# A change to a kernel

A Trainium2 kernel in raw Bass. Each change is traced through the code before it is run; then its result is given, and at the end why.

## The inputs

From the reference program:

~~~python
kernel_name = 'mk_seq_preln_d1_jaxref_r4_85541d'
_drawn_inputs = setup_inputs
def setup_inputs(seed: int=0):
    np.random.seed(seed)
    _w = jnp.asarray
    def _L0_attn_setup():
        import jax, jax.numpy as jnp
        import numpy as np
        B, T, D, H = (64, 128, 256, 256)
        key = jax.random.key(seed)
        k1, k2, k3 = jax.random.split(key, 3)
        scale = 0.02
        return {'x': jax.random.normal(k1, (B, T, D), dtype=jnp.float32), 'Wi': jax.random.normal(k2, (H, D), dtype=jnp.float32) * scale, 'bi': jnp.zeros((H,), dtype=jnp.float32), 'Wh': jax.random.normal(k3, (H, H), dtype=jnp.float32) * scale, 'bh': jnp.zeros((H,), dtype=jnp.float32)}
    _L0_attn_in = _L0_attn_setup()
    def _L0_ffn_setup():
        import jax, jax.numpy as jnp
        import numpy as np
        B, T, D = (4, 512, 256)
        H, DH, E, SEL = (8, 64, 5, 2)
        def _topk_mask(logits, k):
            _, idx = jax.lax.top_k(logits, k)
            return jnp.sum(jax.nn.one_hot(idx, logits.shape[-1], dtype=logits.dtype), axis=-2)
        key = jax.random.key(seed)
        ks = jax.random.split(key, 7)
        s = 0.02
        x = jax.random.normal(ks[0], (B, T, D), dtype=jnp.float32)
        Wq = jax.random.normal(ks[1], (D, H * DH), dtype=jnp.float32) * s
        Wk = jax.random.normal(ks[2], (D, H * DH), dtype=jnp.float32) * s
        Ws = jax.random.normal(ks[3], (D, H * E), dtype=jnp.float32) * s
        Wd = jax.random.normal(ks[4], (D, H * E), dtype=jnp.float32) * s
        Wv = jax.random.normal(ks[5], (E, D, DH), dtype=jnp.float32) * s
        Wo = jax.random.normal(ks[6], (E, DH, D), dtype=jnp.float32) * s
        return {'x': x, 'Wq': Wq, 'Wk': Wk, 'Ws': Ws, 'Wd': Wd, 'Wv': Wv, 'Wo': Wo}
    _L0_ffn_in = _L0_ffn_setup()
    _d = {'L0_attn_x': _L0_attn_in['x'], 'L0_attn_Wi': _L0_attn_in['Wi'], 'L0_attn_bi': _L0_attn_in['bi'], 'L0_attn_Wh': _L0_attn_in['Wh'], 'L0_attn_bh': _L0_attn_in['bh'], 'L0_ffn_Wq': _L0_ffn_in['Wq'], 'L0_ffn_Wk': _L0_ffn_in['Wk'], 'L0_ffn_Ws': _L0_ffn_in['Ws'], 'L0_ffn_Wd': _L0_ffn_in['Wd'], 'L0_ffn_Wv': _L0_ffn_in['Wv'], 'L0_ffn_Wo': _L0_ffn_in['Wo']}
    _x0 = _d['L0_attn_x']
    _d['L0_attn_x'] = jax.random.normal(jax.random.fold_in(jax.random.key(seed), 1), (2, 2048, 256), dtype=_x0.dtype)
    del _x0
    return _d
def setup_inputs(seed=0):
    import zlib
    import numpy as np
    out = dict(_drawn_inputs(seed))
    spreads = {'L0_attn_bi': (0.0, 0.1), 'L0_attn_bh': (0.0, 0.1)}
    factors = {'L0_ffn_Wq': 8.0,
     'L0_ffn_Wk': 8.0,
     'L0_ffn_Ws': 7.448,
     'L0_ffn_Wd': 5.795,
     'L0_ffn_Wv': 2.752,
     'L0_ffn_Wo': 2.773}
    for name, (base, spread) in spreads.items():
        noise = np.random.default_rng([zlib.crc32(name.encode()), seed]).standard_normal(out[name].shape)
        drawn = base * np.exp(spread * noise) if base else spread * noise
        out[name] = jnp.asarray(drawn.astype(out[name].dtype))
    for name, factor in factors.items():
        out[name] = (out[name] * factor).astype(out[name].dtype)
    return out
~~~

## The kernel

This version passes the check below. Parts that the changes do not touch are left out, as marked.

~~~python
from contextlib import ExitStack
import concourse.bass as bass
from concourse import mybir
F32 = mybir.dt.float32
F32R = mybir.dt.float32r
I32 = mybir.dt.int32
ALU = mybir.AluOpType
ACT = mybir.ActivationFunctionType
AX = mybir.AxisListType
P = 128
B, T, D = 2, 2048, 256
DC = D // P
H, DH, E, SEL = 8, 64, 5, 2
EPS = 1e-5
C = P // B
L = T // C
WARM = 16
TOLERANCE = 2.0 ** -21
JT = T // P
XV = E * DH
GL = 2 * H * E
PAIRS = H // 2
def build(nc, x, wi_t, wh_t, bi, bh, wq, wk, w_tok, wo, out):
    dram = {
        name: nc.dram_tensor(name, shape, F32, kind="Internal").ap()
# ... lines 26 to 31 left out
    with ExitStack() as ctx:
        ident = ctx.enter_context(nc.sbuf_tensor("ident", [P, P], F32))
        gates = ctx.enter_context(nc.sbuf_tensor("gates", [P, B * JT, 2 * H, E], F32))
        prepare(nc, dram, x, wi_t, wh_t, bi, bh, w_tok, ident, gates)
        attend(nc, dram, wq, wk, wo, ident, gates, out)
def rsqrt(v, link, y, var, tmp, tmp_bits, var_bits, y_bits):
    link(v.tensor_scalar(tmp_bits, var_bits, 1, None, ALU.logical_shift_right))
    link(v.tensor_scalar(y_bits, tmp_bits, -1.0, float(0x5F3759DF), ALU.mult, ALU.add))
    for _ in range(3):
        link(v.tensor_tensor(tmp, y, y, ALU.mult))
        link(v.tensor_tensor(tmp, tmp, var, ALU.mult))
        link(v.tensor_scalar(tmp, tmp, -0.5, 1.5, ALU.mult, ALU.add))
        link(v.tensor_tensor(y, y, tmp, ALU.mult))
def prepare(nc, dram, x, wi_t, wh_t, bi, bh, w_tok, ident, gates):
    with ExitStack() as ctx:
        def sb(name, shape, dt=F32):
            return ctx.enter_context(nc.sbuf_tensor(name, shape, dt))
        def psum(name):
            return ctx.enter_context(nc.psum_tensor(name, [P, 512], F32))
        def sem(name):
            return ctx.enter_context(nc.semaphore(name))
# ... lines 53 to 91 left out
        G = L // 4
        GROUPS = [2, 3, 0, 1]
        GJ = G // 2
        ROUTED = [(0, GJ), (GJ, 2 * GJ), (2 * GJ, 3 * GJ), (3 * GJ, JT - 1), (JT - 1, JT)]
        PARTS = [(0, G // 2), (G // 2, G), (G, 2 * G), (2 * G, 3 * G), (3 * G, L)]
        PAIR_ORDER = [j for g in GROUPS for j in range(g * G // 2, (g + 1) * G // 2)]
        count = [0]
        def logit_of(t):
            return logit[:, (t % B) * JT + t // B].rearrange("p g e -> p (g e)")
        def counted(ins):
            count[0] += 1
            ins.then_inc(dve, 1)
        def link(ins):
            counted(ins)
            nc.vector.wait_ge(dve, count[0])
# ... lines 107 to 119 left out
        with nc.Block() as block:
# ... lines 121 to 149 left out
            def _(pool):
                nc.gpsimd.memset(ident[:], 0.0).then_inc(ident_zero, 1)
                pool.wait_ge(ident_zero, 1)
                nc.gpsimd.affine_select(out=ident[:], in_=ident[:], compare_op=ALU.not_equal, fill=1.0,
                                        base=0, pattern=[[-1, P]], channel_multiplier=1).then_inc(ident_ok, 1)
                for e in range(E):
                    nc.gpsimd.memset(rank[:, :, :, e], float(e)).then_inc(ranks_zero, 1)
                for n, (lo, hi) in enumerate(PARTS):
                    pool.wait_ge(norm2_known, n + 1)
                    for s in range(lo, hi):
                        nc.gpsimd.tensor_scalar(xn[:, s, :], x_sb[:, s, :], mean[:, s:s + 1], rstd[:, s:s + 1],
                                                ALU.subtract, ALU.mult).then_inc(norm2, 1)
# ... lines 162 to 182 left out
                def start_states(steps):
                    dve_eng.wait_ge(h_ready, 2 * steps)
                    for k in range(DC):
                        last = v.tensor_copy(
                            h_t[:, k, 0, :].rearrange("p (b c) -> p b c", b=B)[:, :, 1:C],
                            h_t[:, k, L, :].rearrange("p (b c) -> p b c", b=B)[:, :, 0:C - 1])
                        last.then_inc(started, 1)
# ... lines 190 to 243 left out
                def transpose_pair(n, j, normed, done):
                    for s2 in range(2):
                        for k in range(DC):
                            last = nc.tensor.transpose(
                                normed[n % 2][:, (2 * k + s2) * P:(2 * k + s2 + 1) * P],
                                xn[:, 2 * j + s2, k * P:(k + 1) * P], ident[:])
                    last.then_inc(done, 1)
                def transposes1(lo, hi):
                    for n in range(lo, hi):
                        pe.wait_ge(norm1, 2 * n + 2)
                        if n >= 2 and n - 2 < 2 * GJ:
                            pe.wait_ge(tp1_act, n - 1)
                        elif n >= 2 and n % 2 == 0:
                            pe.wait_ge(tp1_act, 2 * GJ + (n - 2 * GJ) // 2)
                        elif n >= 2:
                            pe.wait_ge(tp1_dve, (n - 2 * GJ) // 2)
                        transpose_pair(n, PAIR_ORDER[n], tp, tp1)
                def x_part(q, s, alone=False):
                    for m in range(DC):
                        for k in range(DC):
                            last = nc.tensor.matmul(z[q % 2][m][:, 0:P], wi_sb[:, k, m * P:(m + 1) * P],
                                                    xn_t[:, k, s, :], start=(k == 0),
                                                    stop=alone and k == DC - 1)
                        if alone:
                            last.then_inc(z_ready, 1)
                def h_part(parity, steps, slot):
                    for k in range(DC):
                        pe.wait_ge(h_ready, steps * 2 - 1 + k)
                        for m in range(DC):
                            last = nc.tensor.matmul(z[parity][m][:, 0:P], wh_sb[:, k, m * P:(m + 1) * P],
                                                    h_t[:, k, slot, :], start=False, stop=(k == DC - 1))
                            if k == DC - 1:
                                last.then_inc(z_ready, 1)
                def sweep(steps):
                    with pe.Fori(0, L // 2 - 1) as i:
                        h_part(0, i * 2 + steps, i * 2)
                        x_part(1, i * 2 + 1)
                        h_part(1, i * 2 + (steps + 1), i * 2 + 1)
                        x_part(0, i * 2 + 2)
                    h_part(0, steps + (L - 2), L - 2)
                    x_part(1, L - 1)
                    h_part(1, steps + (L - 1), L - 1)
# ... lines 286 to 321 left out
                def back_to_rows(s):
                    if s >= 2:
                        pe.wait_ge(added, s - 1)
                    for k in range(DC):
                        last = nc.tensor.transpose(tp[s % 2][:, k * P:(k + 1) * P], h_t[:, k, s + 1, :],
                                                   ident[:])
                    last.then_inc(back, 1)
                def token_products(j):
                    pe.wait_ge(tp2_out, 2 * (j + 1))
                    for b in range(B):
                        t = 2 * j + b
                        if t >= 4:
                            pe.wait_ge(tok_out, 3 * (t - 3))
                        for k in range(DC):
                            last = nc.tensor.matmul(z[j % 2][b][:, 0:XV + GL], x2_t[:, k, b, j * P:(j + 1) * P],
                                                    w_tok_sb[:, k, :], start=(k == 0), stop=(k == DC - 1))
                        last.then_inc(tok, 1)
# ... lines 339 to 353 left out
            def _(act):
                def transposed1(n):
                    act.wait_ge(tp1, n + 1)
                    nc.scalar.activation(xn_t[:, :, 2 * PAIR_ORDER[n]:2 * PAIR_ORDER[n] + 2, :],
                                         tp[n % 2][:].rearrange("p (k s n) -> p k s n", k=DC, s=2),
                                         ACT.Copy).then_inc(tp1_act, 1)
# ... lines 360 to 362 left out
                def step(parity, steps, slot):
                    for m in range(DC):
                        act.wait_ge(z_ready, steps * 2 + m + 1)
                        nc.scalar.activation(h_t[:, m, slot, :], z[parity][m][:, 0:P], ACT.Tanh,
                                             bias=bias[:, m:m + 1]).then_inc(h_ready, 1)
# ... lines 368 to 388 left out
                for j in range(JT + 1):
                    if j < JT:
                        act.wait_ge(tp2, j + 1)
                        for k in range(DC):
                            nc.scalar.activation(
                                x2_t[:, k, :, j * P:(j + 1) * P].rearrange("p b (s c) -> p b s c", s=2),
                                tk[j % 2][:, 2 * k * P:2 * (k + 1) * P].rearrange("p (s b c) -> p b s c", s=2, b=B),
                                ACT.Copy).then_inc(tp2_out, 1)
                    for b in range(B if j else 0):
                        t = 2 * (j - 1) + b
                        products = z[(j - 1) % 2][b]
                        act.wait_ge(tok, t + 1)
                        nc.scalar.activation(weight[:, b * JT + j - 1, :], products[:, XV:XV + H * E], ACT.Exp,
                                             scale=-1.0).then_inc(tok_out, 1)
                        nc.scalar.activation(logit_of(t), products[:, XV:XV + GL], ACT.Copy).then_inc(tok_out, 1)
                        if t >= 2:
                            act.wait_ge(xv_stored[t % 2], 16 * (t // 2))
                        nc.scalar.activation(tok_sb[:, t % 2, :], products[:, 0:XV], ACT.Copy
                                             ).then_inc(tok_out, 1)
SCALE = DH ** -0.5
CH = 512
NCH = T // CH
ROWS = 2 * JT
UNITS = JT // 2
PBUF = 3
LAG_T = 2
LAG_AV = 6
AV_STEPS = JT // 4
HEAD = LAG_AV
FIRST_SLOTS = range(0, HEAD)
OWN_SLOTS = range(HEAD, ROWS)
NEXT_SLOTS = range(ROWS, ROWS + HEAD)
DVE_UNITS = 3
QUERY_SLOT = {9: 0, 17: 1, 25: 2}
LAST_U = UNITS - 2
TURN = [("k", 0), ("e", 0), ("k", 1), ("e", 1), ("k", 2), ("k", 3),
        ("t", ROWS - 2, 0), ("av", 2, 0), ("t", ROWS - 2, 1), ("t", ROWS - 2, 2), ("av", 2, 1), ("t", ROWS - 2, 3),
        ("t", ROWS - 1, 0), ("av", 3, 0), ("t", ROWS - 1, 1), ("t", ROWS - 1, 2), ("av", 3, 1), ("t", ROWS - 1, 3),
        ("q", 3)]
AHEAD_OF_ALL = [*(("k", n) for n in range(NCH)), *(("q", n) for n in range(NCH))]
def transposes_in(slot):
    return None if slot < LAG_T or slot in (ROWS, ROWS + 1) else slot - LAG_T
def product_in(slot):
    if slot < HEAD or slot >= ROWS + 4:
        return None, None
    return (UNITS - 1, slot - ROWS) if slot >= ROWS else ((slot - HEAD) // 4, (slot - HEAD) % 4)
def output_in(slot):
    n = slot - LAG_AV - 4
    if slot == ROWS:
        return UNITS - 2
    if slot == ROWS + 4:
        return UNITS - 1
    return n // 4 if 0 <= n and slot < ROWS and n % 4 == 0 else None
def copier(t, g):
    two = t in (ROWS - 2, ROWS - 1) or product_in(t + LAG_T)[0] is None
    return "dve" if g == 1 or (g == 3 and two) else "act"
def buffer_of(r):
    return r % ROWS % PBUF
def former_row(r):
    return max(q for q in range(r) if buffer_of(q) == buffer_of(r))
class Ring:
    def __init__(self, slots, turn, before=None):
        self.use, self.act, self.dve = {}, {}, {}
        self.before = before.totals() if before else (0, 0, 0)
        for slot in slots:
# ... lines 454 to 467 left out
        self.key = {n: key for key, n in self.use.items()}
    def add(self, key, act, dve):
        self.use[key] = len(self.use)
        if act:
            self.act[key] = len(self.act)
        if dve:
            self.dve[key] = len(self.dve)
    def totals(self):
        return len(self.use), len(self.act), len(self.dve)
def attend(nc, dram, wq, wk, wo, ident, gates, out):
    AHEAD = Ring(FIRST_SLOTS, AHEAD_OF_ALL)
    BODY = Ring([*OWN_SLOTS, *NEXT_SLOTS], TURN, before=AHEAD)
    A_USE, A_ACT, A_DVE = AHEAD.totals()
    N_USE, N_ACT, N_DVE = BODY.totals()
    assert A_USE % 2 == 0 and N_USE % 2 == 0
    with ExitStack() as ctx:
        def sb(name, shape, dt=F32):
            return ctx.enter_context(nc.sbuf_tensor(name, shape, dt))
        def psum(name, n):
            return ctx.enter_context(nc.psum_tensor(name, [P, n], F32))
        def sem(name):
            return ctx.enter_context(nc.semaphore(name))
# ... lines 490 to 494 left out
        probs = sb("probs", [P, PBUF, T])
# ... lines 496 to 505 left out
        o_t = sb("o_t", [P, 2, 2 * P])
# ... lines 507 to 510 left out
        ring = [psum(f"ring{p}", CH) for p in range(2)]
        av = [psum(f"av{p}", CH) for p in range(2)]
# ... lines 513 to 516 left out
        used, act_out, dve_out = sem("used"), sem("act_out"), sem("dve_out")
        keys, keys_upper, keys_lower = sem("keys"), sem("keys_upper"), sem("keys_lower")
        k_in, q_in = [sem(f"k_in{c}") for c in range(NCH // 2)], [sem(f"q_in{c}") for c in range(NCH)]
        scored, s_out, exp_out = sem("scored"), sem("s_out"), sem("exp_out")
        av_done, av_out = sem("av_done"), sem("av_out")
# ... lines 522 to 526 left out
        def experts_first(n):
            flat = probs[:].rearrange("p a n -> p (a n)")
            return flat[:, 2 * n * XV:2 * (n + 1) * XV].rearrange("p (j e k) -> p j e k", j=2, e=E)
        x1_in, projected, finished, out_in = sem("x1_in"), sem("projected"), sem("finished"), sem("out_in")
        def weigh(e, n, link, experts, to, scratch):
            for h in range(2):
                g_w = gate_v[:, 2 * n:2 * n + 2, h, :].unsqueeze(3).to_broadcast([P, 2, E, DH])
                link(e.tensor_tensor(scratch, experts, g_w, ALU.mult))
                out_h = to[:, 2 * n:2 * n + 2, h, :]
                for k in range(1, E):
                    left = scratch[:, :, 0, :] if k == 1 else out_h
                    ins = e.tensor_tensor(out_h, left, scratch[:, :, k, :], ALU.add)
                    if h == 0 or k < E - 1:
                        link(ins)
            return ins
        def keys_bank(n):
            return s_ps[n // 2][:, (n % 2) * CH:(n % 2 + 1) * CH]
        class Counts:
            def __init__(self, eng, ring_no, b=None, hp=None):
                self.eng, self.ring, self.b = eng, ring_no, b
                self.p = None if b is None else b * PAIRS + hp
            def wait(self, semaphore, n, per_pair, per_seq=0, before=0):
                v = n + before
                if self.p is not None:
                    v = self.p * per_pair + v
                    if per_seq:
                        v = v + self.b * per_seq
                self.eng.wait_ge(semaphore, v)
            def of_turn(self, semaphore, n, each):
                self.wait(semaphore, n, each, 0, 0 if self.p is None else each)
            def used(self, key):
                self.wait(used, self.ring.use[key] + 1, N_USE, JT, self.ring.before[0])
            def act_copied(self, key):
                self.wait(act_out, self.ring.act[key] + 1, N_ACT, JT, self.ring.before[1])
            def dve_copied(self, key):
                self.wait(dve_out, self.ring.dve[key] + 1, N_DVE, 0, self.ring.before[2])
            def copied(self, key):
                if key in self.ring.dve:
                    self.dve_copied(key)
                else:
                    self.act_copied(key)
            def row_copied(self, t):
                self.act_copied(("t", t, 2 if copier(t, 3) == "dve" else 3))
                self.dve_copied(("t", t, 3 if copier(t, 3) == "dve" else 1))
        with nc.Block() as block:
            @block.sync
            def _(sp):
                def load_weights(head_pair):
                    for n, w in enumerate((wk, wq)):
                        sp.dma_start(w_pair[:, :, n, :],
                                     w.rearrange("(k p) n -> p k n", p=P)[:, :, bass.ds(head_pair * P, P)]
                                     ).then_inc(w_in, 16)
                def load_chunk(seq, c):
                    sp.dma_start(xc[:, c], dram["x2t_dram"][:, :, bass.ds(seq, 1), c * CH:(c + 1) * CH]
                                 .rearrange("p k o n -> p k (o n)")).then_inc(x_in[c], 16)
                def load_values(seq, n):
                    sp.dma_start(xv_c[:, n % 2],
                                 dram["xv_dram"][bass.ds(seq, 1), 2 * n:2 * n + 2]
                                 .rearrange("o j p (e k) -> p (o j) e k", e=E)).then_inc(xv_in[n % 2], 16)
                top, bottom = slice(0, DH), slice(DH, P)
                OTHER_HALVES = ((0, bottom, top), (1, top, bottom))
                def lower_queries(c, n):
                    c.dve_copied(("q", n))
                    cs = slice(n * CH, (n + 1) * CH)
                    for h, to, of in OTHER_HALVES:
                        sp.dma_start(q_s[to, h, cs].bitcast(F32), q_low[of, n % 2, :].bitcast(F32)
                                     ).then_inc(q_in[n], 16)
                def twice_keys(c, n):
                    c.of_turn(keys_lower, 2 * n + 2, NCH)
                    cs = slice(2 * n * CH, 2 * (n + 1) * CH)
                    for h, to, of in OTHER_HALVES:
                        sp.dma_start(k_s[to, :, h, cs].bitcast(F32), k_s[of, :, h, cs].bitcast(F32)
                                     ).then_inc(k_in[n], 16)
                load_weights(0)
                load_chunk(0, 0)
                for n in (0, DVE_UNITS, 1, 2, *range(DVE_UNITS + 1, UNITS)):
                    if n == 1:
                        load_chunk(0, 1)
                    sp.dma_start(experts_first(n), dram["xv_dram"][0, 2 * n:2 * n + 2]
                                 .rearrange("j p (e k) -> p j e k", e=E)).then_inc(xv_first[n], 16)
                for c in range(2, NCH):
                    load_chunk(0, c)
                sp.dma_start(wo_sb[:, 0:2, :], wo[0:2 * P].rearrange("(c p) d -> p c d", p=P)).then_inc(wo_in, 16)
                sp.dma_start(wo_sb[0:DH, 2, :], wo[2 * P:XV]).then_inc(wo_in, 16)
                c = Counts(sp, AHEAD)
                for n in range(NCH // 2):
                    twice_keys(c, n)
                for n in range(NCH):
                    lower_queries(c, n)
                with sp.Fori(0, B) as b:
                    with sp.Fori(0, PAIRS) as hp:
# ... lines 618 to 620 left out
                        for n in range(UNITS):
                            if n >= 2:
                                c.wait(v_mixed, n - 1, UNITS)
                            load_values(seq, n)
                            if n == 1:
                                load_weights(pair)
                                sp.wait_ge(out_in, b * (32 * JT) + 16)
                                for chunk in range(NCH):
                                    load_chunk(seq, chunk)
                            if n in (4, 6, 7):
                                lower_queries(c, {4: 0, 6: 1, 7: 2}[n])
                        for n in range(NCH // 2):
                            twice_keys(c, n)
                        lower_queries(c, NCH - 1)
                        c.wait(v_mixed, UNITS, UNITS)
                        c.wait(av_done, UNITS, UNITS)
                        sp.dma_start(v_sb[:], v_next[:]).then_inc(v_in, 16)
                    for n in range(2):
                        sp.dma_start(last[:, 8 * n:8 * n + 8, :],
                                     dram["x1_dram"][bass.ds(b, 1), n * T // 2:(n + 1) * T // 2]
                                     .rearrange("o (j p) d -> p (o j) d", p=P)).then_inc(x1_in, 16)
                    rows = out.rearrange("b (c s) d -> b s c d", s=L)[bass.ds(b, 1)]
                    for j in range(JT):
                        sp.wait_ge(finished, b * JT + (j + 1))
                        for s2 in range(2):
                            sp.dma_start(rows[0, 2 * j + s2], last[s2 * C:(s2 + 1) * C, j, :]).then_inc(out_in, 16)
                sp.wait_ge(out_in, 16 + 32 * JT * B)
            @block.gpsimd
            def _(pool):
                g = nc.gpsimd
                def mix(u, link):
                    for i in range(2):
                        j = 2 * u + i
                        link(g.tensor_tensor(mixed[:], o_rows[:, u % 2, i].unsqueeze(2).to_broadcast([P, 2, E, DH]),
                                             gate_o[:, j].unsqueeze(3).to_broadcast([P, 2, E, DH]), ALU.mult))
                        link(g.tensor_tensor(acc[:, j], acc[:, j], mixed[:, 0], ALU.add))
                        ins = g.tensor_tensor(acc[:, j], acc[:, j], mixed[:, 1], ALU.add)
                        if i == 0:
                            link(ins)
                    ins.then_inc(gated, 1)
                total = [0]
                def link0(ins):
                    total[0] += 1
                    ins.then_inc(pool_chain, 1)
                    pool.wait_ge(pool_chain, total[0])
# ... lines 666 to 678 left out
                LINKS = 2 + 9 * UNITS + 5 * UNITS
# ... lines 680 to 685 left out
                        def link(ins):
                            done[0] += 1
                            ins.then_inc(pool_chain, 1)
                            c.wait(pool_chain, done[0], LINKS, 0, before)
# ... lines 690 to 708 left out
            def _(eng):
                v = nc.vector
                def lower_keys(c, n):
                    c.of_turn(keys_upper, n + 1, NCH)
                    cs = slice(n * CH, (n + 1) * CH)
                    for h in range(2):
                        ps = slice(h * DH, (h + 1) * DH)
                        ins = v.tensor_tensor(k_s[ps, 1, h, cs], keys_bank(n)[ps, :], k_s[ps, 0, h, cs].bitcast(F32),
                                              ALU.subtract)
                    ins.then_inc(keys_lower, 1)
                def lower_queries(c, n):
                    c.act_copied(("q", n))
                    if n >= 2:
                        c.of_turn(q_in[n - 2], 32, 32)
                    elif c.p is not None:
                        c.of_turn(q_in[n - 2 + NCH], 0, 32)
                    cs = slice(n * CH, (n + 1) * CH)
                    for h in range(2):
                        ps = slice(h * DH, (h + 1) * DH)
                        ins = v.tensor_tensor(q_low[ps, n % 2, :], ring[c.ring.use["q", n] % 2][ps, :],
                                              q_s[ps, h, cs].bitcast(F32), ALU.subtract)
                    ins.then_inc(dve_out, 1)
                def scores_out(c, r, c2):
                    c.wait(scored, 2 * r + c2 + 1, 2 * ROWS)
                    if c2 == 0 and r >= PBUF and ("t", former_row(r), 3) in c.ring.use:
                        c.used(("t", former_row(r), 3))
                    if c2 == 1:
                        c.wait(s_out, 2 * r + 1, 2 * ROWS)
                    v.tensor_scalar(probs[:, buffer_of(r), c2 * T // 2:(c2 + 1) * T // 2], s_ps[c2][:],
                                    -SCALE, least[:, r % ROWS, 0:1] if c2 else None, ALU.mult, ALU.min,
                                    accum_out=least[:, r % ROWS, c2:c2 + 1]).then_inc(s_out, 1)
                def transposed_out(c, t, g):
                    c.used(("t", t, g))
                    u = t // 4
                    if u >= 2:
                        c.wait(av_done, u - 1, UNITS)
                    v.tensor_copy(probs_t[:, u % 2, 4 * g:4 * g + 4, t % 2, (t // 2 % 2) * P:(t // 2 % 2 + 1) * P],
                                  ring[c.ring.use["t", t, g] % 2][:].rearrange("p (j n) -> p j n", n=P)
                                  ).then_inc(dve_out, 1)
                def rows_out(c, u):
                    c.wait(exp_out, 4 * u + 4, ROWS)
                    v.tensor_tensor(inv[:], sums[:, 4 * u:4 * u + 4, 0], sums[:, 4 * u:4 * u + 4, 1],
                                    ALU.add).then_inc(dve, 1)
                    c.wait(dve, 2 * u + 1, 2 * UNITS)
                    v.reciprocal(inv[:], inv[:]).then_inc(dve, 1)
                    c.wait(dve, 2 * u + 2, 2 * UNITS)
                    c.used(("o", u))
                    c.wait(gated, u - 1, UNITS, 0, 2)
                    v.tensor_tensor(o_rows[:, u % 2].rearrange("p i h d -> p (i h) d"),
                                    ring[c.ring.use["o", u] % 2][:, 0:2 * P].rearrange("p (n d) -> p n d", d=DH),
                                    inv[:].unsqueeze(2).to_broadcast([P, 4, DH]), ALU.mult
                                    ).then_inc(dve_out, 1)
                def turn(c):
                    for op in TURN:
                        if op[0] == "k":
                            lower_keys(c, op[1])
                        elif op[0] == "q":
                            lower_queries(c, op[1])
                        elif op[0] == "t" and copier(*op[1:]) == "dve":
                            transposed_out(c, *op[1:])
                def one_slot(c, slot):
                    t = transposes_in(slot)
                    scores_out(c, slot, 0)
                    if t is not None:
                        transposed_out(c, t, 1)
                    scores_out(c, slot, 1)
                    if t is not None and copier(t, 3) == "dve":
                        transposed_out(c, t, 3)
                    if slot in QUERY_SLOT:
                        lower_queries(c, QUERY_SLOT[slot])
                    if output_in(slot) is not None:
                        rows_out(c, output_in(slot))
                made = [0]
                def link_first(ins):
                    made[0] += 1
                    ins.then_inc(dve_first, 1)
                    eng.wait_ge(dve_first, made[0])
                scratch = probs_t[:].rearrange("p u j h n -> p (u j h n)")[:, 0:2 * XV].rearrange(
                    "p (j e k) -> p j e k", j=2, e=E)
                eng.wait_ge(first_gates, 1)
                c = Counts(eng, AHEAD)
                for i, (what, n) in enumerate(AHEAD_OF_ALL):
                    if i % 2 == 1 and i // 2 < DVE_UNITS:
                        eng.wait_ge(xv_first[i // 2], 16)
                        weigh(v, i // 2, link_first, experts_first(i // 2), v_sb, scratch
                              ).then_inc(first_mixed_dve, 1)
                        eng.wait_ge(first_mixed_dve, i // 2 + 1)
                        if i // 2 == DVE_UNITS - 1:
                            eng.sem_inc(v_in, 8)
# ... lines 798 to 801 left out
                for slot in FIRST_SLOTS:
                    if slot < PBUF:
                        last_unit = min(UNITS - 1, ((slot + 1) * T - 1) // (2 * XV))
                        eng.wait_ge(first_mixed, last_unit + 1 - DVE_UNITS)
                    one_slot(c, slot)
                with eng.Fori(0, B) as b:
                    eng.wait_ge(used, b * (PAIRS * N_USE + JT) + A_USE)
                    v.memset(acc[:], 0.0).then_inc(acc_zero, 1)
                    with eng.Fori(0, PAIRS) as hp:
                        c = Counts(eng, BODY, b, hp)
                        for slot in OWN_SLOTS:
                            one_slot(c, slot)
                        turn(c)
                        for slot in NEXT_SLOTS:
                            one_slot(c, slot)
                    eng.wait_ge(x1_in, b * 32 + 32)
                    for j in range(JT):
                        eng.wait_ge(projected, b * JT + (j + 1))
                        v.tensor_tensor(last[:, j, :], av[j % 2][:, 0:D], last[:, j, :], ALU.add
                                        ).then_inc(finished, 1)
            @block.tensor
            def _(pe):
                mm = nc.tensor.matmul
                def project(c, n, is_query, bank):
                    c.of_turn(w_in, 32, 32)
                    c.of_turn(x_in[n], 16, 16)
                    for k in range(DC):
                        ins = mm(bank, w_pair[:, k, is_query, :], xc[:, n, k, :], start=(k == 0),
                                 stop=(k == DC - 1))
                    return ins
                def queries(c, n):
                    bank = bank_of(c, ("q", n))
                    project(c, n, 1, bank[:]).then_inc(used, 1)
                def project_keys(c, n):
                    if c.p is not None:
                        c.wait(s_out, 2 * (ROWS - 1) + n // 2 + 1, 2 * ROWS)
                    project(c, n, 0, keys_bank(n)).then_inc(keys, 1)
                def bank_of(c, key):
                    n = c.ring.use[key]
                    if n >= 2:
                        c.copied(c.ring.key[n - 2])
                    elif c.p is None:
                        pass
                    elif n == 0:
                        c.wait(act_out, 0, N_ACT, JT, A_ACT)
                        c.wait(dve_out, -1, N_DVE, 0, A_DVE)
                    else:
                        c.wait(dve_out, 0, N_DVE, 0, A_DVE)
                    return ring[n % 2]
                def scores(c, r, c2):
                    h, i = r % 2, r % ROWS // 2
                    pairs = 1 + r // ROWS
                    if r % 8 == 0 and c2 == 0:
                        c.wait(q_in[r % ROWS // 8], 32 * pairs, 32)
                    if r >= 1:
                        c.wait(s_out, 2 * (r - 1) + c2 + 1, 2 * ROWS)
# ... lines 858 to 865 left out
                def transposes(c, t, g):
                    to = bank_of(c, ("t", t, g))
                    c.wait(exp_out, t + 1, ROWS)
                    for n in range(4):
                        ins = nc.tensor.transpose(to[:, n * P:(n + 1) * P],
                                                  probs[:, buffer_of(t), (4 * g + n) * P:(4 * g + n + 1) * P],
                                                  ident[:])
                    ins.then_inc(used, 1)
                def product(c, u, part, half):
                    if part == 0 and half == 0:
                        if u == 0:
                            c.wait(act_out, 0, N_ACT, JT, A_ACT)
                            c.wait(dve_out, 0, N_DVE, 0, A_DVE)
                            c.wait(v_in, 16, 16)
                        else:
                            c.row_copied(4 * u + 3)
                        if u >= 2:
                            c.wait(av_out, u - 1, UNITS)
                    for j in range(part * AV_STEPS + half * 2, part * AV_STEPS + half * 2 + 2):
                        for h in range(2):
                            ins = mm(av[u % 2][h * DH:(h + 1) * DH, 0:2 * P], v_sb[:, j, h, :],
                                     probs_t[:, u % 2, j, h, :], start=(j == 0), stop=(j == JT - 1))
                    if part == 3 and half == 1:
                        ins.then_inc(av_done, 1)
                def output(c, u):
                    bank = bank_of(c, ("o", u))
                    c.wait(av_out, u + 1, UNITS)
                    for i in range(2):
                        ins = nc.tensor.transpose(bank[:, i * P:(i + 1) * P],
                                                  o_t[:, u % 2, i * P:(i + 1) * P], ident[:])
                    ins.then_inc(used, 1)
                def turn(c):
                    for op in TURN:
                        if op[0] == "k":
                            project_keys(c, op[1])
                        elif op[0] == "q":
                            queries(c, op[1])
                        elif op[0] == "t":
                            transposes(c, *op[1:])
                        elif op[0] == "av":
                            product(c, LAST_U, *op[1:])
                def one_slot(c, slot):
                    t = transposes_in(slot)
                    u, part = product_in(slot)
                    scores(c, slot, 0)
                    if t is not None:
                        transposes(c, t, 0)
                    if u is not None:
                        product(c, u, part, 0)
                    if t is not None:
                        transposes(c, t, 1)
                    scores(c, slot, 1)
                    if t is not None:
                        transposes(c, t, 2)
                    if u is not None:
                        product(c, u, part, 1)
                    if t is not None:
                        transposes(c, t, 3)
                    if slot in QUERY_SLOT:
                        queries(c, QUERY_SLOT[slot])
                    if output_in(slot) is not None:
                        output(c, output_in(slot))
# ... lines 928 to 934 left out
                    one_slot(c, slot)
                with pe.Fori(0, B) as b:
                    with pe.Fori(0, PAIRS) as hp:
                        c = Counts(pe, BODY, b, hp)
                        for slot in OWN_SLOTS:
                            one_slot(c, slot)
                        turn(c)
                        for slot in NEXT_SLOTS:
                            one_slot(c, slot)
                    pe.wait_ge(wo_in, 32)
                    pe.wait_ge(dve_out, b * (PAIRS * N_DVE) + (PAIRS * N_DVE + A_DVE))
                    pe.wait_ge(act_out, b * (PAIRS * N_ACT + JT) + (PAIRS * N_ACT + A_ACT))
                    for j in range(JT + 1):
                        if j < JT:
                            pe.wait_ge(gated, b * (PAIRS * UNITS) + ((PAIRS - 1) * UNITS + 2 + j // 2 + 1))
                            if j >= 2:
                                pe.wait_ge(act_out, b * (PAIRS * N_ACT + JT) + (PAIRS * N_ACT + A_ACT + j - 1))
                            a = acc[:, j].rearrange("p e d -> p (e d)")
                            for k in range(3):
                                w = P if k < 2 else DH
                                ins = nc.tensor.transpose(ring[j % 2][0:w, k * P:(k + 1) * P],
                                                          a[:, k * P:k * P + w], ident[:])
                            ins.then_inc(used, 1)
                        if j >= 1:
                            i = j - 1
                            pe.wait_ge(act_out, b * (PAIRS * N_ACT + JT) + (PAIRS * N_ACT + A_ACT + i + 1))
                            if i >= 2:
                                pe.wait_ge(finished, b * JT + (i - 1))
# ... lines 963 to 969 left out
            def _(act):
                a = nc.scalar.activation
                def upper_parts(to, n, src):
                    for h in range(2):
                        ps = slice(h * DH, (h + 1) * DH)
                        ins = a(to[ps, h, n * CH:(n + 1) * CH], src[ps, :], ACT.Copy)
                    return ins
                def upper_keys(c, n):
                    c.of_turn(keys, n + 1, NCH)
                    upper_parts(k_s[:, 0], n, keys_bank(n)).then_inc(keys_upper, 1)
                def upper_queries(c, n):
                    c.used(("q", n))
                    upper_parts(q_s, n, ring[c.ring.use["q", n] % 2]).then_inc(act_out, 1)
                def exponentials(c, r, half):
                    if half == 0:
                        c.wait(s_out, 2 * r + 2, 2 * ROWS)
                    x = probs[:, buffer_of(r), half * T // 2:(half + 1) * T // 2]
                    ins = a(x, x, ACT.Exp, bias=least[:, r % ROWS, 1:2], scale=-1.0,
                            accum_out=sums[:, r % ROWS, half:half + 1])
                    if half:
                        ins.then_inc(exp_out, 1)
                def transposed_out(c, t, g):
                    c.used(("t", t, g))
                    u = t // 4
                    if u >= 2:
                        c.wait(av_done, u - 1, UNITS)
                    a(probs_t[:, u % 2, 4 * g:4 * g + 4, t % 2, (t // 2 % 2) * P:(t // 2 % 2 + 1) * P],
                      ring[c.ring.use["t", t, g] % 2][:].rearrange("p (j n) -> p j n", n=P), ACT.Copy
                      ).then_inc(act_out, 1)
                def turn(c):
                    for op in TURN:
                        if op[0] == "e":
                            exponentials(c, ROWS - 1, op[1])
                        elif op[0] == "k":
                            upper_keys(c, op[1])
                        elif op[0] == "q":
                            upper_queries(c, op[1])
                        elif op[0] == "t" and copier(*op[1:]) == "act":
                            transposed_out(c, *op[1:])
                def one_slot(c, slot):
                    r, t = slot - 1, transposes_in(slot)
                    new_row = slot not in (0, ROWS)
                    if new_row:
                        exponentials(c, r, 0)
                    if t is not None:
                        transposed_out(c, t, 0)
                    if new_row:
                        exponentials(c, r, 1)
                    if output_in(slot) is not None:
                        u = output_in(slot)
                        c.wait(av_done, u + 1, UNITS)
                        if u >= 2:
                            c.used(("o", u - 2))
                        a(o_t[:, u % 2, :], av[u % 2][:, 0:2 * P], ACT.Copy).then_inc(av_out, 1)
                    if t is not None:
                        transposed_out(c, t, 2)
                        if copier(t, 3) == "act":
                            transposed_out(c, t, 3)
                    if slot in QUERY_SLOT:
                        upper_queries(c, QUERY_SLOT[slot])
# ... lines 1030 to 1036 left out
                    one_slot(c, slot)
                with act.Fori(0, B) as b:
                    with act.Fori(0, PAIRS) as hp:
                        c = Counts(act, BODY, b, hp)
                        for slot in OWN_SLOTS:
                            one_slot(c, slot)
                        turn(c)
                        for slot in NEXT_SLOTS:
                            one_slot(c, slot)
                    for n in (NCH - 2, NCH - 1):
                        act.wait_ge(q_in[n], b * (32 * PAIRS) + 32 * (PAIRS + 1))
                    for j in range(JT):
                        act.wait_ge(used, b * (PAIRS * N_USE + JT) + (PAIRS * N_USE + A_USE + j + 1))
                        if j >= 2:
                            act.wait_ge(projected, b * JT + (j - 1))
                        a(acc_t[:, j % 2, 0:2, :], ring[j % 2][:, 0:2 * P].rearrange("p (c n) -> p c n", c=2), ACT.Copy)
                        a(acc_t[0:DH, j % 2, 2, :], ring[j % 2][0:DH, 2 * P:3 * P], ACT.Copy).then_inc(act_out, 1)
_INS = ["x", "wi_t", "wh_t", "bi", "bh", "wq", "wk", "w_tok", "wo"]
def kernel(L0_attn_x, L0_attn_Wi, L0_attn_bi, L0_attn_Wh, L0_attn_bh, L0_ffn_Wq, L0_ffn_Wk, L0_ffn_Ws,
# ... lines 1056 to 1073 left out
    args = [nc.dram_tensor(k, arrays[k].shape, mybir.dt.from_np(arrays[k].dtype), kind="ExternalInput").ap()
            for k in _INS]
    out = nc.dram_tensor("out", [B, T, D], F32, kind="ExternalOutput").ap()
# ... lines 1077 to 1080 left out
~~~

## The check

Each version is built for the chip and then run in the instruction-level simulator with its race detector on. The run must end, and the outputs must be finite and agree with the reference within bounds. A version can fail by a data race, a semaphore race, a deadlock, NaN or inf, wrong values, a read of memory that it has not written, or a refusal by the build. The simulator fills memory that was never written with NaN and refuses most reads of bytes that still belong to an earlier tile.

## Change 1, to the kernel above

~~~diff
--- before.py
+++ after.py
@@ -418,13 +418,15 @@
 FIRST_SLOTS = range(0, HEAD)
 OWN_SLOTS = range(HEAD, ROWS)
 NEXT_SLOTS = range(ROWS, ROWS + HEAD)
-DVE_UNITS = 3
+DVE_UNITS = 2
 QUERY_SLOT = {9: 0, 17: 1, 25: 2}
 LAST_U = UNITS - 2
 TURN = [("k", 0), ("e", 0), ("k", 1), ("e", 1), ("k", 2), ("k", 3),
         ("t", ROWS - 2, 0), ("av", 2, 0), ("t", ROWS - 2, 1), ("t", ROWS - 2, 2), ("av", 2, 1), ("t", ROWS - 2, 3),
         ("t", ROWS - 1, 0), ("av", 3, 0), ("t", ROWS - 1, 1), ("t", ROWS - 1, 2), ("av", 3, 1), ("t", ROWS - 1, 3),
         ("q", 3)]
+LAST_TURN = [op for op in TURN if op[0] not in ("k", "q")]
+NO_QUERIES, NO_ROWS = [("q", 3)], [[("t", ROWS + n, g) for n in rows for g in range(4)] for rows in ((0, 1, 2), (3,))]
 AHEAD_OF_ALL = [*(("k", n) for n in range(NCH)), *(("q", n) for n in range(NCH))]
 def transposes_in(slot):
     return None if slot < LAG_T or slot in (ROWS, ROWS + 1) else slot - LAG_T
@@ -554,6 +556,15 @@
                 self.eng.wait_ge(semaphore, v)
             def of_turn(self, semaphore, n, each):
                 self.wait(semaphore, n, each, 0, 0 if self.p is None else each)
+            def goes_on(self):
+                return self.p < B * PAIRS - 1
+            def ends(self):
+                return self.p == B * PAIRS - 1
+            def passed(self, semaphore, keys):
+                numbers = {id(used): self.ring.use, id(act_out): self.ring.act, id(dve_out): self.ring.dve}
+                n = len([k for k in keys if k in numbers[id(semaphore)]])
+                if n:
+                    self.eng.drain().then_inc(semaphore, n)
             def used(self, key):
                 self.wait(used, self.ring.use[key] + 1, N_USE, JT, self.ring.before[0])
             def act_copied(self, key):
@@ -629,9 +640,10 @@
                                     load_chunk(seq, chunk)
                             if n in (4, 6, 7):
                                 lower_queries(c, {4: 0, 6: 1, 7: 2}[n])
-                        for n in range(NCH // 2):
-                            twice_keys(c, n)
-                        lower_queries(c, NCH - 1)
+                        with sp.If(c.goes_on()):
+                            for n in range(NCH // 2):
+                                twice_keys(c, n)
+                            lower_queries(c, NCH - 1)
                         c.wait(v_mixed, UNITS, UNITS)
                         c.wait(av_done, UNITS, UNITS)
                         sp.dma_start(v_sb[:], v_next[:]).then_inc(v_in, 16)
@@ -758,8 +770,8 @@
                                     ring[c.ring.use["o", u] % 2][:, 0:2 * P].rearrange("p (n d) -> p n d", d=DH),
                                     inv[:].unsqueeze(2).to_broadcast([P, 4, DH]), ALU.mult
                                     ).then_inc(dve_out, 1)
-                def turn(c):
-                    for op in TURN:
+                def turn(c, ops):
+                    for op in ops:
                         if op[0] == "k":
                             lower_keys(c, op[1])
                         elif op[0] == "q":
@@ -811,9 +823,17 @@
                         c = Counts(eng, BODY, b, hp)
                         for slot in OWN_SLOTS:
                             one_slot(c, slot)
-                        turn(c)
-                        for slot in NEXT_SLOTS:
-                            one_slot(c, slot)
+                        with eng.If(c.goes_on()):
+                            turn(c, TURN)
+                            for slot in NEXT_SLOTS:
+                                one_slot(c, slot)
+                        with eng.If(c.ends()):
+                            turn(c, LAST_TURN)
+                            c.passed(dve_out, NO_QUERIES)
+                            rows_out(c, UNITS - 2)
+                            c.passed(dve_out, NO_ROWS[0])
+                            rows_out(c, UNITS - 1)
+                            c.passed(dve_out, NO_ROWS[1])
                     eng.wait_ge(x1_in, b * 32 + 32)
                     for j in range(JT):
                         eng.wait_ge(projected, b * JT + (j + 1))
@@ -894,8 +914,8 @@
                         ins = nc.tensor.transpose(bank[:, i * P:(i + 1) * P],
                                                   o_t[:, u % 2, i * P:(i + 1) * P], ident[:])
                     ins.then_inc(used, 1)
-                def turn(c):
-                    for op in TURN:
+                def turn(c, ops):
+                    for op in ops:
                         if op[0] == "k":
                             project_keys(c, op[1])
                         elif op[0] == "q":
@@ -938,9 +958,22 @@
                         c = Counts(pe, BODY, b, hp)
                         for slot in OWN_SLOTS:
                             one_slot(c, slot)
-                        turn(c)
-                        for slot in NEXT_SLOTS:
-                            one_slot(c, slot)
+                        with pe.If(c.goes_on()):
+                            turn(c, TURN)
+                            for slot in NEXT_SLOTS:
+                                one_slot(c, slot)
+                        with pe.If(c.ends()):
+                            turn(c, LAST_TURN)
+                            c.passed(used, NO_QUERIES)
+                            product(c, UNITS - 1, 0, 0)
+                            output(c, UNITS - 2)
+                            for part in range(4):
+                                for half in range(2):
+                                    if (part, half) != (0, 0):
+                                        product(c, UNITS - 1, part, half)
+                            c.passed(used, NO_ROWS[0])
+                            output(c, UNITS - 1)
+                            c.passed(used, NO_ROWS[1])
                     pe.wait_ge(wo_in, 32)
                     pe.wait_ge(dve_out, b * (PAIRS * N_DVE) + (PAIRS * N_DVE + A_DVE))
                     pe.wait_ge(act_out, b * (PAIRS * N_ACT + JT) + (PAIRS * N_ACT + A_ACT))
@@ -996,8 +1029,13 @@
                     a(probs_t[:, u % 2, 4 * g:4 * g + 4, t % 2, (t // 2 % 2) * P:(t // 2 % 2 + 1) * P],
                       ring[c.ring.use["t", t, g] % 2][:].rearrange("p (j n) -> p j n", n=P), ACT.Copy
                       ).then_inc(act_out, 1)
-                def turn(c):
-                    for op in TURN:
+                def output_out(c, u):
+                    c.wait(av_done, u + 1, UNITS)
+                    if u >= 2:
+                        c.used(("o", u - 2))
+                    a(o_t[:, u % 2, :], av[u % 2][:, 0:2 * P], ACT.Copy).then_inc(av_out, 1)
+                def turn(c, ops):
+                    for op in ops:
                         if op[0] == "e":
                             exponentials(c, ROWS - 1, op[1])
                         elif op[0] == "k":
@@ -1016,11 +1054,7 @@
                     if new_row:
                         exponentials(c, r, 1)
                     if output_in(slot) is not None:
-                        u = output_in(slot)
-                        c.wait(av_done, u + 1, UNITS)
-                        if u >= 2:
-                            c.used(("o", u - 2))
-                        a(o_t[:, u % 2, :], av[u % 2][:, 0:2 * P], ACT.Copy).then_inc(av_out, 1)
+                        output_out(c, output_in(slot))
                     if t is not None:
                         transposed_out(c, t, 2)
                         if copier(t, 3) == "act":
@@ -1040,11 +1074,19 @@
                         c = Counts(act, BODY, b, hp)
                         for slot in OWN_SLOTS:
                             one_slot(c, slot)
-                        turn(c)
-                        for slot in NEXT_SLOTS:
-                            one_slot(c, slot)
+                        with act.If(c.goes_on()):
+                            turn(c, TURN)
+                            for slot in NEXT_SLOTS:
+                                one_slot(c, slot)
+                        with act.If(c.ends()):
+                            turn(c, LAST_TURN)
+                            c.passed(act_out, NO_QUERIES)
+                            output_out(c, UNITS - 2)
+                            c.passed(act_out, NO_ROWS[0])
+                            output_out(c, UNITS - 1)
+                            c.passed(act_out, NO_ROWS[1])
                     for n in (NCH - 2, NCH - 1):
-                        act.wait_ge(q_in[n], b * (32 * PAIRS) + 32 * (PAIRS + 1))
+                        act.wait_ge(q_in[n], b * (32 * PAIRS - (32 if n == NCH - 1 else 0)) + 32 * (PAIRS + 1))
                     for j in range(JT):
                         act.wait_ge(used, b * (PAIRS * N_USE + JT) + (PAIRS * N_USE + A_USE + j + 1))
                         if j >= 2:
~~~

### Trace

1. The diff, in order.
- `DVE_UNITS` goes from 3 to 2. It feeds the Sync load order, the split of first-pair units between Vector and Pool, `v_in`, and the `first_mixed` bound.
- `LAST_TURN`, `NO_QUERIES` and `NO_ROWS` are new key lists.
- `Counts` gains `goes_on`, `ends` and `passed`; the last puts increments on a drain.
- Sync: `twice_keys` and `lower_queries(c, NCH - 1)` become conditional (`k_in`, `q_in[3]`).
- Vector, Tensor and Scalar: the turn and `NEXT_SLOTS` are split into a going-on and an ending branch (`used`, `act_out`, `dve_out`, ring banks, `av`, `o_t`).
- Scalar: `output_out` is factored out, and the final `q_in` wait changes.

2. `q_in` totals. `q_in[2]` gets 32 from AHEAD plus 32 in each of 8 pairs, since its call sits in the units loop and stays unconditional. Its wait is 160 at b=0 and 128+160=288 at b=1, and the total is 32+256=288. `q_in[3]` loses the last pair, so its total is 32+7*32=256. The new wait at b=1 is (128-32)+160=256, and at b=0 it is 160, reached after four pairs. Both are met.

3. Do the skipped ring entries keep the numbering? In the last pair `LAST_TURN` keeps the "e", "t" and "av" ops and drops "k" and "q". `NO_QUERIES` stands for ("q",3). The next slots carry o6 at slot 32, t32 at slot 34, t33 at 35, t34 and o7 at 36, and t35 at 37. `NO_ROWS` splits as t32 to t34, then t35, around o7. On `used` the increments are 1, o6, 12, o7, 4, which restores the totals. `passed` counts only keys present in each ring dictionary, so `act_out` and `dve_out` get their own shares. The ring body is partly left out, but the slot functions fix these keys.

4. Can `passed` signal before work ends? The Trainium skill's PSUM page says a standalone increment belongs on a drain, which waits for the engine to go idle. `self.eng.drain().then_inc(semaphore, n)` has that form.

5. Bank hazards in the ending branch. With t31 g3 at ring number x, q3 is x+1, o6 is x+2, t32 to t34 fill x+3 to x+14, and o7 is x+15. o6 waits for the copy of x, which is the last real user of its bank. o7 waits for x+13, t34 g2, which Scalar supplies by `passed` after `output_out(c, UNITS - 2)`. That needs `av_done` 7 of the pair, from LAST_TURN's ("av",3,1), so no cycle forms. o7's bank was last really used by t31 g2, copied by Scalar before those increments. Scalar's `output_out` for u=7 asks for `("o", 5)`, long done. `rows_out(6)` asks for o6 and exp_out 28. These close.

6. Product of u=7. Tensor runs part 0 half 0 first, which calls `row_copied(31)`, asking for t31 g2 on act and g3 on dve, both produced in LAST_TURN. It also waits on `av_out` for u=5. The remaining seven halves follow and part 3 half 1 increments `av_done`. Sync's `c.wait(av_done, UNITS, UNITS)` is met. Skipping next-pair scores leaves `scored` and `s_out` short only after their last use.

7. Now `DVE_UNITS = 2`. Vector's first work is units 0 and 1, with `eng.sem_inc(v_in, 8)` after i//2 == 1. Pool's unit range is in left-out lines. The bound `last_unit + 1 - DVE_UNITS` has slot 0: last_unit = 2047//640 = 3, giving 2; slot 1: 4095//640 = 6, giving 5; slot 2: min(7, 9) = 7, giving 6. These fit Pool taking units 2 to 7.

8. What does the Sync load order become? The line is `for n in (0, DVE_UNITS, 1, 2, *range(DVE_UNITS + 1, UNITS))`. With 3 it ran 0, 3, 1, 2, 4, 5, 6, 7, each unit once. With 2 it runs 0, 2, 1, 2, 3, 4, 5, 6, 7. Unit 2 is loaded twice.

9. The two transfers: `sp.dma_start(experts_first(2), dram["xv_dram"][0, 4:6]...).then_inc(xv_first[2], 16)` occurs at positions two and four. The destination is `flat[:, 1280:1920]` of `probs` on all 128 partitions, the same bytes both times. Between them Sync issues only `load_chunk(0, 1)` and unit 1's load, with no wait.

10. Could queue order close this? The Trainium skill's DMA page says two DMAs through the same engine or queue are not ordered in their writes, and that the completion semaphore is the available ordering. No `wait_ge` on `xv_first[2]` stands on Sync between the two issues. The writes are therefore unordered, whatever equal values they carry.

11. The readers. Vector only waits on xv_first 0 and 1; unit 2's consumer is in the left-out Pool lines. A 16-wait there would leave its reads beside the second write. Its semaphore then totals 32, and the same DMA page warns that two in-flight DMAs sharing one semaphore can fill a count together. That is a semaphore race as well, but it rests on the reader's wait, whereas the write against write stands on printed lines alone and arises once the second transfer runs.

12. Later overlap: `scores_out` for row 0 writes `probs[:, 0, :]`, elements 0 to 2047, which cover 1280 to 1919. It waits for `first_mixed` and not directly for the second load.

13. Weighing. The ending branch, its counts and the `q_in` totals trace clean. The duplicated load of unit 2 is present on every schedule, before any pair loop starts. The forecast is a data race between two unordered DMA writes into `probs`, with a semaphore race on `xv_first[2]` as the nearest alternative name for the same fault.

Verdict before the run: it fails with a data race (chance of passing: 4 in 100).

### Result

The version failed with a data race.

~~~text
RaceCondition: Single-core race (core 0)
WRITE(probs) without proper synchronization with prior op WRITE(probs) that updates xv_first2 to 16, but this WRITE only waited on xv_first2 >= 0. Both are SDMA packets (numbered per (queue, engine) ring, over the whole run, in the order their producers registered them): prior is packets on HWDGE queue of SP (qSPDynamicHW) engines 0,1,2,3,4,5,6,7,8,9,10,11,12,13,14,15 (#61 on engine 0); current is packets on HWDGE queue of SP (qSPDynamicHW) engines 0,1,2,3,4,5,6,7,8,9,10,11,12,13,14,15 (#64 on engine 0): same ring (engine 0), but no packet from #61 up to (not including) #64 carries DMB or WB,  [cut]
Prior Instruction I-3112 :  SP DMACopy out=[dt.float32@probs_set+1280:[[6144, 128], [320, 2], [1, 320]]] in=[dt.float32@xv_dram_set+163840:[[320, 128], [40960, 2], [1, 320]]] queue=qSPDynamicHW mode=Copy oob_is_err=True cce_op=AluOpType.bypass single_packet=False ant_dge_precooked=True  update:S[xv_first2]+=16
Current Instruction I-3115 :  SP DMACopy out=[dt.float32@probs_set+1280:[[6144, 128], [320, 2], [1, 320]]] in=[dt.float32@xv_dram_set+163840:[[320, 128], [40960, 2], [1, 320]]] queue=qSPDynamicHW mode=Copy oob_is_err=True cce_op=AluOpType.bypass single_packet=False ant_dge_precooked=True  update:S[xv_first2]+=16
~~~

## Trying a fix

Step 8 found it: the fixed 2 in Sync's load tuple repeats `DVE_UNITS`, now 2. I-3112 and I-3115 are step 9's transfers at `probs_set+1280`, both updating `xv_first2`. The repair can issue each unit once; dropping the repeat keeps the new split and needs no wait.

~~~diff
--- before.py
+++ after.py
@@ -611,5 +611,5 @@
                 load_weights(0)
                 load_chunk(0, 0)
-                for n in (0, DVE_UNITS, 1, 2, *range(DVE_UNITS + 1, UNITS)):
+                for n in (0, DVE_UNITS, *(m for m in range(1, UNITS) if m != DVE_UNITS)):
                     if n == 1:
                         load_chunk(0, 1)
~~~

The order becomes 0, 2, 1, 3, 4, 5, 6, 7. Each `xv_first` semaphore receives 16 once and no two loads share bytes of `probs`. `load_chunk(0, 1)` still goes out just before unit 1. The risk lies in code the first run never reached: the left-out Pool range, which likely starts at `DVE_UNITS`, and the ending branch with its drain increments. The printed totals for that branch close, so a pass is more likely than not. Chance of passing: 80 in 100.

The patched version passed the check.

The pass confirms that with one load of unit 2 the rest of change 1 runs clean, ending branches and drain increments included. It does not prove behavior on a chip, where the patched version was not run. The patch cures the fault and adds no wait. It gives up only the repeated load; `DVE_UNITS = 2` and the early load of unit 2 stay. The forecast's Pool range was a guess at left-out lines, marked as likely.

## Why change 1 failed

The deciding rule is on the Trainium skill's DMA page and agrees with the message: one queue does not order the writes of two DMAs, only a completion semaphore does. Before the change, `DVE_UNITS = 3` made the Sync list 0, 3, 1, 2, 4, 5, 6, 7, so no two loads shared bytes of `probs` and no wait was needed.

Chip harm is unclear. The two writes carry equal bytes. With both in flight, they could mix completion counts on the shared semaphore, but the wait of unit 2's reader is left out.

The trace in hindsight. The forecast was right. Steps 8 to 10 decided it and hold: the load order written out, the shared destination, and the missing completion wait. Recounted: `q_in` totals 288 and 256, the bounds 2, 5 and 6, and o7 at x+15 waiting for x+13. Step 7's Pool range and step 11's reader rested on left-out lines. Step 3's key order rested on the partly left-out `Ring`. The failing run settles the write against write. It does not settle the count mixing of step 11 or the score overlap of step 12. The patched version has neither in that form, since each `xv_first[n]` receives one load. The failing run did not test the ending branches; the patched version passed with them in place, which agrees with steps 2 to 6.

To carry over. When a constant that is spliced into a hand-written index list changes, write out the list for the new value and check that each index appears exactly once. A repeated DMA load needs a completion wait between the two writes, even when they carry the same bytes on the same queue.
